# Group-norm low-half pass on GpSimd with a two-slot fp32 staging buffer, and per-half completion semaphores for spreading the softmax inverses

A Trainium2 kernel in raw Bass, reviewed for correctness before it was run.

## The reference

~~~python
import numpy as np
import jax
import jax.numpy as jnp
def _softmax(x, axis=-1):
    return jax.nn.softmax(x, axis=axis)
def _gelu(x):
    return jax.nn.gelu(x, approximate=True)
def _silu(x):
    return jax.nn.silu(x)
def _sigmoid(x):
    return jax.nn.sigmoid(x)
def _layernorm(x, axis=-1, eps=1e-5):
    m = jnp.mean(x, axis=axis, keepdims=True)
    v = jnp.var(x, axis=axis, keepdims=True)
    return (x - m) / jnp.sqrt(v + eps)
def _scatter_add(tgt, idx, src, axis=0):
    return tgt.at[idx].add(src)
def _segment_sum(src, seg, n):
    return jax.ops.segment_sum(src, seg, n)
kernel_name = 'mk_conv_seq_d1_conv_nchw512_5f3a53'
def setup_inputs(seed: int = 0):
    np.random.seed(seed)
    _w = jnp.asarray
    def _rec_inputs():
        import jax
        import jax.numpy as jnp
        _gk = jax.random.key(seed)
        x = 7.22e-05 + 1 * jax.random.normal(jax.random.fold_in(_gk, 1), (16, 512, 32, 32), jnp.float32)
        return x
    x = _rec_inputs()
    def _L0_conv_setup():
        import jax, jax.numpy as jnp
        import numpy as np
        import math
        GROUPS = 32
        EPS = 1e-05
        NUM_HEADS = 8
        def group_norm(x, gamma, beta):
            B, C, T = x.shape
            xg = x.reshape(B, GROUPS, C // GROUPS, T)
            mean = xg.mean(axis=(2, 3), keepdims=True)
            var = xg.var(axis=(2, 3), keepdims=True)
            xn = (xg - mean) * jax.lax.rsqrt(var + EPS)
            return xn.reshape(B, C, T) * gamma[None, :, None] + beta[None, :, None]
        def qkv_attention(qkv, num_heads):
            B, C3, T = qkv.shape
            split = C3 // (3 * num_heads)
            q, k, v = jnp.split(qkv, 3, axis=1)
            scale = 1.0 / math.sqrt(math.sqrt(split))
            q = (q * scale).reshape(B * num_heads, split, T)
            k = (k * scale).reshape(B * num_heads, split, T)
            v = v.reshape(B * num_heads, split, T)
            w = jnp.einsum('bct,bcs->bts', q, k)
            w = jax.nn.softmax(w.astype(jnp.float32), axis=-1).astype(w.dtype)
            out = jnp.einsum('bts,bcs->bct', w, v)
            return out.reshape(B, -1, T)
        key = jax.random.key(seed)
        ks = jax.random.split(key, 6)
        B, C, H, W = (16, 512, 32, 32)
        x = jax.random.normal(ks[0], (B, C, H, W), dtype=jnp.float32)
        gamma = jnp.ones((C,), jnp.float32)
        beta = jnp.zeros((C,), jnp.float32)
        w_qkv = jax.random.normal(ks[1], (3 * C, C), jnp.float32) * (1.0 / math.sqrt(C))
        b_qkv = jax.random.normal(ks[2], (3 * C,), jnp.float32) * 0.01
        w_proj = jax.random.normal(ks[3], (C, C), jnp.float32) * (1.0 / math.sqrt(C))
        b_proj = jax.random.normal(ks[4], (C,), jnp.float32) * 0.01
        return {'x': x, 'gamma': gamma, 'beta': beta, 'w_qkv': w_qkv, 'b_qkv': b_qkv, 'w_proj': w_proj, 'b_proj': b_proj}
    _L0_conv_all = _L0_conv_setup()
    _L0_conv_in = {k: v for k, v in _L0_conv_all.items() if k in ('gamma', 'beta', 'w_qkv', 'b_qkv', 'w_proj', 'b_proj', )}
    del _L0_conv_all
    return {
        "x": x,
        "L0_conv_gamma": _L0_conv_in["gamma"],
        "L0_conv_beta": _L0_conv_in["beta"],
        "L0_conv_w_qkv": _L0_conv_in["w_qkv"],
        "L0_conv_b_qkv": _L0_conv_in["b_qkv"],
        "L0_conv_w_proj": _L0_conv_in["w_proj"],
        "L0_conv_b_proj": _L0_conv_in["b_proj"],
    }
def reference(x, L0_conv_gamma, L0_conv_beta, L0_conv_w_qkv, L0_conv_b_qkv, L0_conv_w_proj, L0_conv_b_proj):
    import jax
    import jax.numpy as jnp
    def _L0_conv_ref(x, gamma, beta, w_qkv, b_qkv, w_proj, b_proj):
        import jax, jax.numpy as jnp
        import numpy as np
        import math
        GROUPS = 32
        EPS = 1e-05
        NUM_HEADS = 8
        def group_norm(x, gamma, beta):
            B, C, T = x.shape
            xg = x.reshape(B, GROUPS, C // GROUPS, T)
            mean = xg.mean(axis=(2, 3), keepdims=True)
            var = xg.var(axis=(2, 3), keepdims=True)
            xn = (xg - mean) * jax.lax.rsqrt(var + EPS)
            return xn.reshape(B, C, T) * gamma[None, :, None] + beta[None, :, None]
        def qkv_attention(qkv, num_heads):
            B, C3, T = qkv.shape
            split = C3 // (3 * num_heads)
            q, k, v = jnp.split(qkv, 3, axis=1)
            scale = 1.0 / math.sqrt(math.sqrt(split))
            q = (q * scale).reshape(B * num_heads, split, T)
            k = (k * scale).reshape(B * num_heads, split, T)
            v = v.reshape(B * num_heads, split, T)
            w = jnp.einsum('bct,bcs->bts', q, k)
            w = jax.nn.softmax(w.astype(jnp.float32), axis=-1).astype(w.dtype)
            out = jnp.einsum('bts,bcs->bct', w, v)
            return out.reshape(B, -1, T)
        b, c = (x.shape[0], x.shape[1])
        spatial = x.shape[2:]
        xf = x.reshape(b, c, -1)
        xn = group_norm(xf, gamma, beta)
        qkv = jnp.einsum('oc,bct->bot', w_qkv, xn) + b_qkv[None, :, None]
        h = qkv_attention(qkv, NUM_HEADS)
        h = jnp.einsum('oc,bct->bot', w_proj, h) + b_proj[None, :, None]
        return (xn + h).reshape(b, c, *spatial)
    def _gn(v, G=32, eps=1e-5):
        B_, C_, H_, W_ = v.shape
        g = v.reshape(B_, G, C_ // G, H_, W_)
        m = jnp.mean(g, axis=(2, 3, 4), keepdims=True)
        s = jnp.var(g, axis=(2, 3, 4), keepdims=True)
        return ((g - m) / jnp.sqrt(s + eps)).reshape(v.shape)
    def _ln_c(v, eps=1e-6):
        m = jnp.mean(v, axis=1, keepdims=True)
        s = jnp.var(v, axis=1, keepdims=True)
        return (v - m) / jnp.sqrt(s + eps)
    def _ln_t(v, eps=1e-5):
        m = jnp.mean(v, axis=-1, keepdims=True)
        s = jnp.var(v, axis=-1, keepdims=True)
        return (v - m) / jnp.sqrt(s + eps)
    def _to_tokens(v):
        B_, C_, H_, W_ = v.shape
        return v.reshape(B_, C_, H_ * W_).transpose(0, 2, 1)
    def _from_tokens(t, like):
        B_, C_, H_, W_ = like.shape
        return t.transpose(0, 2, 1).reshape(B_, C_, H_, W_)
    x = _L0_conv_ref(x, L0_conv_gamma, L0_conv_beta, L0_conv_w_qkv, L0_conv_b_qkv, L0_conv_w_proj, L0_conv_b_proj)
    return x
_drawn_inputs = setup_inputs
def setup_inputs(seed=0):
    import zlib
    import numpy as np
    out = dict(_drawn_inputs(seed))
    spreads = {'L0_conv_gamma': (1.0, 0.2), 'L0_conv_beta': (0.0, 0.1)}
    factors = {'L0_conv_b_qkv': 5.983, 'L0_conv_b_proj': 6.11}
    for name, (base, spread) in spreads.items():
        noise = np.random.default_rng([zlib.crc32(name.encode()), seed]).standard_normal(out[name].shape)
        drawn = base * np.exp(spread * noise) if base else spread * noise
        out[name] = jnp.asarray(drawn.astype(out[name].dtype))
    for name, factor in factors.items():
        out[name] = (out[name] * factor).astype(out[name].dtype)
    return out
~~~

## The kernel before

This version failed with a data race:

~~~text
RaceCondition: Single-core race (core 0)
WRITE(xn32) without proper synchronization with prior op READ(xn32) which is Pool instruction #18, but this WRITE is only synchronized with Pool instructions through #17.
Prior Instruction I-663 :  PL TensorTensor wait:S[xn_done]>=1 out=[dt.float16@xl_set:[[4096, 128], [1, 1024]]] in=[dt.float32@xn32_set:[[1024, 128], [1, 1024]], dt.float16@xh_set:[[4096, 128], [1, 1024]]] op=AluOpType.subtract  update:S[xl_done]++1
Current Instruction I-664 :  PL TensorScalarPtr out=[dt.float32@xn32_set:[[1024, 128], [1, 1024]]] in=[dt.float32@x_sb_set+1024:[[4096, 128], [1, 1024]], dt.float32@gn_scale_set+1:[[4, 128], [1, 1]], dt.float32@gn_shift_set+1:[[4, 128], [1, 1]]] op0=AluOpType.mult reverse0=False op1=AluOpType.add reverse1=False apply_transpose=False is_tensor_scalar_addr=False is_scalar_tensor_tensor=False is_tensor_tensor_scan=False negate_second_output=False  update:S[xn_done]++1
~~~

~~~python
import concourse.bass as bass
from concourse import mybir
from contextlib import ExitStack
B, C, T = 16, 512, 1024
HEADS, D, GROUPS, EPS = 8, 64, 32, 1e-5
P = 128
CT = C // P
PAIRS = HEADS // 2
HALF = T // 2
KT = T // P
STEPS = 2 * KT
QUARTER = HALF // 2
RING = 4
NORM_STEPS = (5, 7, 9, 11)
WS = 16.0
MS = 2048.0
def attention_block_kernel(nc, x, gamma, beta, w_qkv_t, b_qkv, w_proj_t, b_proj, out):
    f32, f16 = mybir.dt.float32, mybir.dt.float16
    ALU = mybir.AluOpType
    ACT = mybir.ActivationFunctionType
    AX = mybir.AxisListType
    x_v = x.rearrange("b (c p) t -> b p c t", p=P)
    out_v = out.rearrange("b (c p) t -> b p c t", p=P)
    wqkv_v = w_qkv_t.rearrange("(c p) o -> p c o", p=P)
    wproj_v = w_proj_t.rearrange("(c p) o -> p c o", p=P)
    ctx = ExitStack()
    with ctx:
        def sb(name, shape, dt):
            return ctx.enter_context(nc.sbuf_tensor(name, shape, dt))
        def pb(name, shape, dt):
            return ctx.enter_context(nc.psum_tensor(name, shape, dt))
        def sem(name):
            return ctx.enter_context(nc.semaphore(name))
        wq_h = sb("wq_h", [P, CT, 3 * C], f16)
        wq_l = sb("wq_l", [P, CT, 3 * C], f16)
        wp_h = sb("wp_h", [P, CT, C], f16)
        wp_l = sb("wp_l", [P, CT, C], f16)
        x_sb = sb("x_sb", [P, CT, T], f32)
        resid = sb("resid", [P, CT, T], f32)
        xh = sb("xh", [P, CT, T], f16)
        xl = sb("xl", [P, CT, T], f16)
        xn32 = sb("xn32", [P, T], f32)
        nat_h = sb("nat_h", [P, 2, T], f16)
        nat_l = sb("nat_l", [P, 2, T], f16)
        q_cross = sb("q_cross", [P, 2, 2, T], f16)
        k_cross = sb("k_cross", [P, 2, 2, T], f16)
        q_main = sb("q_main", [D + 1, 2, 2, T], f16)
        k_main = sb("k_main", [D + 1, 2, 2, T], f16)
        vh = sb("vh", [P, KT, C], f16)
        vl = sb("vl", [P, KT, C], f16)
        ones = sb("ones", [P, D], f16)
        p32 = sb("p32", [P, 2, 2, HALF], f32)
        ph = sb("ph", [P, RING, 2, HALF], f16)
        pl = sb("pl", [P, RING, 2, HALF], f16)
        sums_sb = sb("sums_sb", [P, 2, QUARTER], f32)
        inv_sum = sb("inv_sum", [P, 2, QUARTER], f32)
        inv_all = sb("inv_all", [P, 2, HALF], f32)
        att32 = sb("att32", [P, 2, HALF], f32)
        ah = sb("ah", [P, PAIRS, T], f16)
        al = sb("al", [P, PAIRS, T], f16)
        stage = sb("stage", [P, 2, T], f32)
        max_part = sb("max_part", [P, KT, 2, 2], f32)
        max_all = sb("max_all", [P, 2, KT], f32)
        max_row = sb("max_row", [2 * KT, P], f16)
        ident = sb("ident", [P, P], f32)
        group_avg = sb("group_avg", [P, P], f32)
        bq16 = sb("bq16", [P, 3 * CT], f32)
        bias_raw = sb("bias_raw", [P, 3 * CT], f32)
        bproj = sb("bproj", [P, CT], f32)
        gam = sb("gam", [P, CT], f32)
        bet = sb("bet", [P, CT], f32)
        minus_half = sb("minus_half", [P, CT], f32)
        stats = sb("stats", [P, CT, 2, 6], f32)
        mv = sb("mv", [P, CT, 2], f32)
        gmean = sb("gmean", [P, CT], f32)
        dev = sb("dev", [P, CT], f32)
        dev2 = sb("dev2", [P, CT], f32)
        chan_var = sb("chan_var", [P, CT], f32)
        var_eps = sb("var_eps", [P, CT], f32)
        rstd = sb("rstd", [P, CT], f32)
        gn_scale = sb("gn_scale", [P, CT], f32)
        mean_sc = sb("mean_sc", [P, CT], f32)
        gn_shift = sb("gn_shift", [P, CT], f32)
        resid_shift = sb("resid_shift", [P, CT], f32)
        slots = pb("slots", [P, 2, 2, HALF], f32)
        side = pb("side", [P, 2, HALF], f32)
        acc = pb("acc", [P, HALF], f32)
        sums = pb("sums", [P, HALF], f32)
        w_loaded = [sem(f"w_loaded{i}") for i in range(2)]
        small_loaded = sem("small_loaded")
        x_loaded = [sem(f"x_loaded{c}") for c in range(CT)]
        w_split_h = sem("w_split_h")
        w_split_l = sem("w_split_l")
        consts_ready = sem("consts_ready")
        rows_ready = sem("rows_ready")
        bias_ready = sem("bias_ready")
        stats_done = sem("stats_done")
        aggr_done = sem("aggr_done")
        gmean_summed = sem("gmean_summed")
        gmean_copied = sem("gmean_copied")
        dev_done = sem("dev_done")
        dev2_done = sem("dev2_done")
        chan_var_done = sem("chan_var_done")
        gvar_summed = sem("gvar_summed")
        var_eps_done = sem("var_eps_done")
        affine = sem("affine")
        xh_done = sem("xh_done")
        xn_done = sem("xn_done")
        xl_done = sem("xl_done")
        resid_done = sem("resid_done")
        qk_summed = sem("qk_summed")
        qk_hi = sem("qk_hi")
        qk_lo = sem("qk_lo")
        stacked = sem("stacked")
        v_summed = sem("v_summed")
        v_hi = sem("v_hi")
        v_lo = sem("v_lo")
        max_tile = sem("max_tile")
        max_reduced = sem("max_reduced")
        max_combined = sem("max_combined")
        max_turned = sem("max_turned")
        max_scaled = sem("max_scaled")
        max_stacked = sem("max_stacked")
        scored = sem("scored")
        exp_done = sem("exp_done")
        ph_done = sem("ph_done")
        pl_done = sem("pl_done")
        pv_done = sem("pv_done")
        half_read = sem("half_read")
        inv_done = sem("inv_done")
        inv_spread = sem("inv_spread")
        att_scaled = sem("att_scaled")
        att_biased = sem("att_biased")
        att_hi = sem("att_hi")
        att_lo = sem("att_lo")
        proj_summed = sem("proj_summed")
        out_ready = sem("out_ready")
        out_stored = [sem(f"out_stored{i}") for i in range(2)]
        block = ctx.enter_context(nc.Block())
        STACKED = 12 * 16
        SPREAD = 8 * 16
        def raw_w(c):
            flat = resid[:, 2 * (c % 2):2 * (c % 2) + 2, :].rearrange("p a t -> p (a t)")
            return flat[:, 0:3 * C], flat[:, 3 * C:4 * C]
        def two_banks(t):
            return t.rearrange("p a t -> p (a t)")
        @block.sync
        def _(sp):
            sp.dma_start(bias_raw[:, :], b_qkv).then_inc(small_loaded, 16)
            sp.dma_start(bproj[:, :], b_proj).then_inc(small_loaded, 16)
            sp.dma_start(gam[:, :], gamma).then_inc(small_loaded, 16)
            sp.dma_start(bet[:, :], beta).then_inc(small_loaded, 16)
            for c in range(CT):
                sp.dma_start(x_sb[:, c, :], x_v[0, :, c, :]).then_inc(x_loaded[c], 16)
            for c in range(CT):
                if c >= 2:
                    sp.wait_ge(w_split_l, 2 * (c - 1))
                sp.dma_start(raw_w(c)[0], wqkv_v[:, c, :]).then_inc(w_loaded[c % 2], 16)
                sp.dma_start(raw_w(c)[1], wproj_v[:, c, :]).then_inc(w_loaded[c % 2], 16)
            def stack_pair(g, par):
                sp.wait_ge(qk_lo, 2 * g + 2)
                for dst, row, src, qk in ((q_cross, 0, nat_h, 0), (q_cross, D, nat_l, 0),
                                          (k_cross, 0, nat_l, 1), (k_cross, D, nat_h, 1),
                                          (q_main, 0, nat_h, 0), (k_main, 0, nat_h, 1)):
                    for h in range(2):
                        sp.dma_start(dst[row:row + D, par, h, :], src[h * D:(h + 1) * D, qk, :]).then_inc(stacked, 16)
            def stack_max(g, par):
                sp.wait_ge(max_scaled, g + 1)
                for h in range(2):
                    sp.dma_start(q_main[D:D + 1, par, h, :].rearrange("o (n t) -> o n t", t=P),
                                 max_row[h * KT:(h + 1) * KT, :]).then_inc(max_stacked, 16)
            def spread_inverses(g):
                for u in range(2):
                    sp.wait_ge(inv_done, 2 * g + u + 1)
                    for h in range(2):
                        for q in range(2):
                            for k in range(2):
                                src = 32 * (2 * h + q)
                                dst = 32 * (2 * h + k)
                                sp.dma_start(inv_all[dst:dst + 32, u, q * QUARTER:(q + 1) * QUARTER],
                                             inv_sum[src:src + 32, u, :]).then_inc(inv_spread, 16)
            def store_out(b):
                for j in range(CT):
                    sp.wait_ge(out_ready, CT * b + j + 1)
                    sp.dma_start(out_v[b, :, j, :], stage[:, j % 2, :]).then_inc(out_stored[j % 2], 16)
            def turn(b, before, after, p, first, last):
                g = b * PAIRS + p
                stack_max(g, p % 2)
                if not (first and p == 0):
                    spread_inverses(g - 1)
                if p == 0 and not first:
                    store_out(before)
                if not (last and p == PAIRS - 1):
                    if not (first and p == 0):
                        sp.wait_ge(scored, STEPS * g)
                    stack_pair(g + 1, (p + 1) % 2)
                if p == 1 and not last:
                    for c in range(CT):
                        sp.wait_ge(resid_done, CT * b + c + 1)
                        sp.dma_start(x_sb[:, c, :], x_v[after, :, c, :]).then_inc(x_loaded[c], 16)
            stack_pair(0, 0)
            for p in range(PAIRS):
                turn(0, None, 1, p, True, False)
            with sp.Fori(1, B - 1) as b:
                before, after = sp.snap(b - 1), sp.snap(b + 1)
                for p in range(PAIRS):
                    turn(b, before, after, p, False, False)
            for p in range(PAIRS):
                turn(B - 1, B - 2, None, p, False, True)
            spread_inverses(B * PAIRS - 1)
            store_out(B - 1)
            for i in range(2):
                sp.wait_ge(out_stored[i], 16 * CT // 2 * B)
        @block.gpsimd
        def _(pool):
            nc.gpsimd.memset(ident[:, :], 0.0).then_inc(consts_ready, 1)
            pool.wait_ge(consts_ready, 1)
            nc.gpsimd.affine_select(out=ident[:, :], in_=ident[:, :], compare_op=ALU.not_equal, fill=1.0,
                                    base=0, pattern=[[-1, P]], channel_multiplier=1).then_inc(consts_ready, 1)
            n = C // GROUPS
            nc.gpsimd.memset(group_avg[:, :], 1.0 / n).then_inc(consts_ready, 1)
            pool.wait_ge(consts_ready, 3)
            ga = group_avg[:, :].rearrange("p (g j) -> p g j", j=n)
            nc.gpsimd.affine_select(out=ga, in_=ga, compare_op=ALU.is_ge, fill=0.0,
                                    base=0, pattern=[[-n, P // n], [0, n]], channel_multiplier=1).then_inc(consts_ready, 1)
            pool.wait_ge(consts_ready, 4)
            nc.gpsimd.affine_select(out=ga, in_=ga, compare_op=ALU.is_ge, fill=0.0,
                                    base=n - 1, pattern=[[n, P // n], [0, n]], channel_multiplier=-1).then_inc(consts_ready, 1)
            nc.gpsimd.memset(minus_half[:, :], -0.5).then_inc(consts_ready, 1)
            pool.wait_ge(small_loaded, 64)
            pool.wait_ge(consts_ready, 6)
            def group_norm(nb):
                tt = nc.gpsimd.tensor_tensor
                pool.wait_ge(var_eps_done, nb + 1)
                tt(rstd[:, :], var_eps[:, :], minus_half[:, :], ALU.pow).then_inc(affine, 1)
                pool.wait_ge(affine, 5 * nb + 1)
                tt(gn_scale[:, :], rstd[:, :], gam[:, :], ALU.mult).then_inc(affine, 1)
                pool.wait_ge(affine, 5 * nb + 2)
                tt(mean_sc[:, :], gmean[:, :], gn_scale[:, :], ALU.mult).then_inc(affine, 1)
                pool.wait_ge(affine, 5 * nb + 3)
                tt(gn_shift[:, :], bet[:, :], mean_sc[:, :], ALU.subtract).then_inc(affine, 1)
                pool.wait_ge(affine, 5 * nb + 4)
                tt(resid_shift[:, :], gn_shift[:, :], bproj[:, :], ALU.add).then_inc(affine, 1)
                for c in range(CT):
                    nc.gpsimd.tensor_scalar(xn32[:, :], x_sb[:, c, :], gn_scale[:, c:c + 1], gn_shift[:, c:c + 1],
                                            ALU.mult, ALU.add).then_inc(xn_done, 1)
                    pool.wait_ge(xh_done, CT * nb + c + 1)
                    pool.wait_ge(xn_done, CT * nb + c + 1)
                    tt(xl[:, c, :], xn32[:, :], xh[:, c, :], ALU.subtract).then_inc(xl_done, 1)
            def finish_pair(g, p):
                tt = nc.gpsimd.tensor_tensor
                for u in range(2):
                    n = 2 * g + u
                    pool.wait_ge(inv_spread, SPREAD * (n + 1))
                    tt(att32[:, u, :], att32[:, u, :], inv_all[:, u, :], ALU.mult).then_inc(att_scaled, 1)
                for u in range(2):
                    pool.wait_ge(att_hi, 2 * g + u + 1)
                    tt(al[:, p, u * HALF:(u + 1) * HALF], att32[:, u, :], ah[:, p, u * HALF:(u + 1) * HALF],
                       ALU.subtract).then_inc(att_lo, 1)
            def turn(b, p, first, last):
                if not (first and p == 0):
                    finish_pair(b * PAIRS + p - 1, (p - 1) % PAIRS)
                if p == 2 and not last:
                    group_norm(b + 1)
            group_norm(0)
            for p in range(PAIRS):
                turn(0, p, True, False)
            with pool.Fori(1, B - 1) as b:
                for p in range(PAIRS):
                    turn(b, p, False, False)
            for p in range(PAIRS):
                turn(B - 1, p, False, True)
            finish_pair(B * PAIRS - 1, PAIRS - 1)
        @block.scalar
        def _(act):
            def normalise(nb, c):
                if c == 0:
                    act.wait_ge(affine, 5 * (nb + 1))
                    act.wait_ge(qk_summed, 2 * PAIRS * nb)
                nc.scalar.activation(xh[:, c, :], x_sb[:, c, :], ACT.Identity, bias=gn_shift[:, c:c + 1],
                                     scale=gn_scale[:, c:c + 1]).then_inc(xh_done, 1)
            def make_residual(b, c):
                nc.scalar.activation(resid[:, c, :], x_sb[:, c, :], ACT.Identity, bias=resid_shift[:, c:c + 1],
                                     scale=gn_scale[:, c:c + 1]).then_inc(resid_done, 1)
            def qk_high(g, i, p, first=False):
                if i == 0 and not first:
                    act.wait_ge(stacked, STACKED * g)
                    act.wait_ge(max_tile, STEPS * g)
                act.wait_ge(qk_summed, 2 * g + i + 1)
                src = slots[:, 0, :, :] if i == 0 else side[:, :, :]
                nc.scalar.activation(nat_h[:, i, :], two_banks(src), ACT.Identity,
                                     bias=bq16[:, i * CT + p:i * CT + p + 1]).then_inc(qk_hi, 1)
            def v_high(b):
                for j in range(KT // 2):
                    act.wait_ge(v_summed, 4 * b + j + 1)
                    nc.scalar.activation(vh[:, 2 * j:2 * j + 2, :], slots[:, j % 2, :, :], ACT.Copy).then_inc(v_hi, 1)
            def numerators(g, s):
                n = g * STEPS + s
                act.wait_ge(scored, n + 1)
                if s >= 2:
                    act.wait_ge(pl_done, n - 1)
                nc.scalar.activation(p32[:, s % 2, :, :], slots[:, s % 2, :, :], ACT.Exp,
                                     scale=1.0 / MS).then_inc(exp_done, 1)
                act.wait_ge(exp_done, n + 1)
                if s >= RING:
                    act.wait_ge(pv_done, n - RING + 1)
                nc.scalar.activation(ph[:, s % RING, :, :], p32[:, s % 2, :, :], ACT.Copy).then_inc(ph_done, 1)
            def read_half(g, u, first=False):
                act.wait_ge(pv_done, g * STEPS + (u + 1) * KT)
                if not first:
                    act.wait_ge(att_lo, 2 * g)
                nc.scalar.activation(att32[:, u, :], acc[:, :], ACT.Copy)
                nc.scalar.activation(sums_sb[:, u, :], sums[:, 0:QUARTER], ACT.Copy).then_inc(half_read, 1)
            def finish_pair(g, p):
                for u in range(2):
                    act.wait_ge(att_scaled, 2 * g + u + 1)
                    nc.scalar.activation(att32[:, u, :], att32[:, u, :], ACT.Identity,
                                         bias=bq16[:, 2 * CT + p:2 * CT + p + 1]).then_inc(att_biased, 1)
                    act.wait_ge(att_biased, 2 * g + u + 1)
                    nc.scalar.activation(ah[:, p, u * HALF:(u + 1) * HALF], att32[:, u, :], ACT.Copy).then_inc(att_hi, 1)
            def turn(b, p, first, last):
                g = b * PAIRS + p
                has_next = not (last and p == PAIRS - 1)
                if has_next:
                    qk_high(g + 1, 0, (p + 1) % PAIRS)
                if not (first and p == 0):
                    read_half(g - 1, 1, first=first and p == 1)
                if p == 0:
                    v_high(b)
                    if not first:
                        finish_pair(g - 1, PAIRS - 1)
                if p == 1:
                    if not first:
                        act.wait_ge(out_ready, CT * b)
                    for c in range(CT):
                        make_residual(b, c)
                numerators(g, 0)
                numerators(g, 1)
                if has_next:
                    qk_high(g + 1, 1, (p + 1) % PAIRS)
                if p == 1:
                    act.wait_ge(proj_summed, CT * b)
                if p > 0:
                    finish_pair(g - 1, p - 1)
                for s in range(2, STEPS):
                    numerators(g, s)
                    if s == KT + 1:
                        read_half(g, 0, first=first and p == 0)
                    if p == 2 and not last and s in NORM_STEPS:
                        normalise(b + 1, NORM_STEPS.index(s))
            for c in range(CT):
                normalise(0, c)
            for c in range(CT):
                act.wait_ge(w_loaded[c % 2], 32 * (c // 2 + 1))
                nc.scalar.activation(wq_h[:, c, :], raw_w(c)[0], ACT.Copy, scale=WS).then_inc(w_split_h, 1)
                nc.scalar.activation(wp_h[:, c, :], raw_w(c)[1], ACT.Copy, scale=WS).then_inc(w_split_h, 1)
            act.wait_ge(bias_ready, 1)
            qk_high(0, 0, 0, first=True)
            qk_high(0, 1, 0)
            act.wait_ge(w_split_l, 2 * CT)
            for p in range(PAIRS):
                turn(0, p, True, False)
            with act.Fori(1, B - 1) as b:
                for p in range(PAIRS):
                    turn(b, p, False, False)
            for p in range(PAIRS):
                turn(B - 1, p, False, True)
            read_half(B * PAIRS - 1, 1)
            finish_pair(B * PAIRS - 1, PAIRS - 1)
        @block.vector
        def _(dve):
            nc.vector.memset(ones[:, :], 1.0).then_inc(rows_ready, 1)
            nc.vector.memset(k_main[D:D + 1, :, :, :], MS).then_inc(rows_ready, 1)
            dve.wait_ge(small_loaded, 64)
            nc.vector.tensor_scalar(bq16[:, :], bias_raw[:, :], WS, None, ALU.mult).then_inc(bias_ready, 1)
            def gn_stats(nb):
                for c in range(CT):
                    dve.wait_ge(x_loaded[c], 16 * (nb + 1))
                    for a in range(2):
                        nc.vector.bn_stats(stats[:, c, a, :], x_sb[:, c, a * HALF:(a + 1) * HALF]).then_inc(stats_done, 1)
            def gn_aggregate():
                for c in range(CT):
                    nc.vector.bn_aggr(mv[:, c, :], stats[:, c, :, :].rearrange("p a s -> p (a s)")).then_inc(aggr_done, 1)
            def gn_center(nb):
                dve.wait_ge(gmean_summed, nb + 1)
                nc.vector.tensor_copy(gmean[:, :], acc[:, 0:CT]).then_inc(gmean_copied, 1)
                dve.wait_ge(gmean_copied, nb + 1)
                nc.vector.tensor_tensor(dev[:, :], mv[:, :, 0], gmean[:, :], ALU.subtract).then_inc(dev_done, 1)
                dve.wait_ge(dev_done, nb + 1)
                nc.vector.tensor_tensor(dev2[:, :], dev[:, :], dev[:, :], ALU.mult).then_inc(dev2_done, 1)
                dve.wait_ge(dev2_done, nb + 1)
                nc.vector.tensor_tensor(chan_var[:, :], dev2[:, :], mv[:, :, 1], ALU.add).then_inc(chan_var_done, 1)
            def gn_var(nb):
                dve.wait_ge(gvar_summed, nb + 1)
                nc.vector.tensor_scalar(var_eps[:, :], acc[:, 0:CT], EPS, None, ALU.add).then_inc(var_eps_done, 1)
            def qk_low(g, i, p):
                dve.wait_ge(qk_hi, 2 * g + i + 1)
                src = slots[:, 0, :, :] if i == 0 else side[:, :, :]
                nc.vector.scalar_tensor_tensor(
                    out=nat_l[:, i, :], in0=two_banks(src), scalar=bq16[:, i * CT + p:i * CT + p + 1],
                    in1=nat_h[:, i, :], op0=ALU.add, op1=ALU.subtract).then_inc(qk_lo, 1)
            def v_low(b):
                for j in range(KT // 2):
                    dve.wait_ge(v_hi, 4 * b + j + 1)
                    nc.vector.tensor_tensor(vl[:, 2 * j:2 * j + 2, :], slots[:, j % 2, :, :], vh[:, 2 * j:2 * j + 2, :],
                                            ALU.subtract).then_inc(v_lo, 1)
            def max_reduce(g, m):
                dve.wait_ge(max_tile, g * STEPS + m + 1)
                nc.vector.tensor_reduce(max_part[:, m // 2, m % 2, :], side[:, :, :], axis=AX.X,
                                        op=ALU.max).then_inc(max_reduced, 1)
            def max_finish(g, first=False):
                dve.wait_ge(max_reduced, (g + 1) * STEPS)
                nc.vector.tensor_tensor(max_all[:, :, :].rearrange("p h n -> p n h"), max_part[:, :, 0, :],
                                        max_part[:, :, 1, :], ALU.max).then_inc(max_combined, 1)
                dve.wait_ge(max_turned, g + 1)
                if not first:
                    dve.wait_ge(max_stacked, 32 * g)
                nc.vector.tensor_scalar(max_row[:, :], side[0:2 * KT, 0, 0:P], -1.0 / MS, None,
                                        ALU.mult).then_inc(max_scaled, 1)
            def low_numerators(g, s):
                n = g * STEPS + s
                dve.wait_ge(ph_done, n + 1)
                if s >= RING:
                    dve.wait_ge(pv_done, n - RING + 1)
                nc.vector.tensor_tensor(pl[:, s % RING, :, :], p32[:, s % 2, :, :], ph[:, s % RING, :, :],
                                        ALU.subtract).then_inc(pl_done, 1)
            def invert(g, u, first=False):
                dve.wait_ge(half_read, 2 * g + u + 1)
                if not first:
                    dve.wait_ge(inv_spread, SPREAD * 2 * g)
                nc.vector.reciprocal(inv_sum[:, u, :], sums_sb[:, u, :]).then_inc(inv_done, 1)
            def project(b, first=False):
                for j in range(CT):
                    dve.wait_ge(proj_summed, CT * b + j + 1)
                    if j >= 2 or not first:
                        dve.wait_ge(out_stored[j % 2], 16 * (CT // 2 * b + j // 2))
                    if j == 0:
                        dve.wait_ge(resid_done, CT * (b + 1))
                    nc.vector.scalar_tensor_tensor(
                        out=stage[:, j % 2, :], in0=two_banks(slots[:, j % 2, :, :]),
                        scalar=1.0 / (WS * WS), in1=resid[:, j, :], op0=ALU.mult, op1=ALU.add).then_inc(out_ready, 1)
            def turn(b, p, first, last):
                g = b * PAIRS + p
                has_next = not (last and p == PAIRS - 1)
                start = first and p == 0
                max_reduce(g, STEPS - 2)
                max_reduce(g, STEPS - 1)
                max_finish(g, first=start)
                if has_next:
                    qk_low(g + 1, 0, (p + 1) % PAIRS)
                if not start:
                    invert(g - 1, 0, first=first and p == 1)
                    invert(g - 1, 1, first=first and p == 1)
                if p == 0:
                    v_low(b)
                    if not first:
                        project(b - 1, first=isinstance(b, int) and b == 1)
                if p == 2 and not last:
                    gn_stats(b + 1)
                low_numerators(g, 0)
                if p == 2 and not last:
                    dve.wait_ge(stats_done, 2 * CT * (b + 2))
                low_numerators(g, 1)
                if p == 2 and not last:
                    gn_aggregate()
                if has_next:
                    qk_low(g + 1, 1, (p + 1) % PAIRS)
                if p == 2 and not last:
                    gn_center(b + 1)
                for s in range(2, STEPS):
                    if has_next:
                        max_reduce(g + 1, s - 2)
                    if p == 2 and not last and s == 2:
                        gn_var(b + 1)
                    low_numerators(g, s)
            gn_stats(0)
            dve.wait_ge(stats_done, 2 * CT)
            gn_aggregate()
            gn_center(0)
            gn_var(0)
            dve.wait_ge(bias_ready, 1)
            for c in range(CT):
                dve.wait_ge(w_split_h, 2 * c + 2)
                nc.vector.scalar_tensor_tensor(out=wq_l[:, c, :], in0=raw_w(c)[0], scalar=WS, in1=wq_h[:, c, :],
                                               op0=ALU.mult, op1=ALU.subtract).then_inc(w_split_l, 1)
                nc.vector.scalar_tensor_tensor(out=wp_l[:, c, :], in0=raw_w(c)[1], scalar=WS, in1=wp_h[:, c, :],
                                               op0=ALU.mult, op1=ALU.subtract).then_inc(w_split_l, 1)
            qk_low(0, 0, 0)
            qk_low(0, 1, 0)
            for m in range(STEPS - 2):
                max_reduce(0, m)
            for p in range(PAIRS):
                turn(0, p, True, False)
            with dve.Fori(1, B - 1) as b:
                for p in range(PAIRS):
                    turn(b, p, False, False)
            for p in range(PAIRS):
                turn(B - 1, p, False, True)
            invert(B * PAIRS - 1, 0)
            invert(B * PAIRS - 1, 1)
            project(B - 1)
        @block.tensor
        def _(pe):
            mm = nc.tensor.matmul
            pe.wait_ge(consts_ready, 6)
            pe.wait_ge(rows_ready, 2)
            def gn_group_mean(nb):
                pe.wait_ge(aggr_done, CT * (nb + 1))
                mm(acc[:, 0:CT], group_avg[:, :], mv[:, :, 0], start=True, stop=True).then_inc(gmean_summed, 1)
            def gn_group_var(nb):
                pe.wait_ge(chan_var_done, nb + 1)
                mm(acc[:, 0:CT], group_avg[:, :], chan_var[:, :], start=True, stop=True).then_inc(gvar_summed, 1)
            def three(bank, parts):
                last = None
                terms = [(w[i], m[j]) for w, m in parts for i, j in ((0, 0), (0, 1), (1, 0))]
                for t, (w, m) in enumerate(terms):
                    last = mm(bank, w, m, start=t == 0, stop=t == len(terms) - 1)
                return last
            def qk_project(i, a, p):
                cols = slice(i * C + p * P, i * C + (p + 1) * P)
                half = slice(a * HALF, (a + 1) * HALF)
                bank = slots[:, 0, a, :] if i == 0 else side[:, a, :]
                last = three(bank, [((wq_h[:, c, cols], wq_l[:, c, cols]), (xh[:, c, half], xl[:, c, half]))
                                    for c in range(CT)])
                if a == 1:
                    last.then_inc(qk_summed, 1)
            def v_project(b, free):
                for j in range(KT // 2):
                    if j < 2:
                        free(j)
                    else:
                        pe.wait_ge(v_lo, 4 * b + j - 1)
                    for a in range(2):
                        pos = slice((2 * j + a) * P, (2 * j + a + 1) * P)
                        last = three(slots[:, j % 2, a, :], [((xh[:, c, pos], xl[:, c, pos]),
                                                              (wq_h[:, c, 2 * C:3 * C], wq_l[:, c, 2 * C:3 * C]))
                                                             for c in range(CT)])
                    last.then_inc(v_summed, 1)
            def max_pass(g, m):
                if m == 0:
                    pe.wait_ge(qk_lo, 2 * g + 2)
                else:
                    pe.wait_ge(max_reduced, g * STEPS + m)
                q0, k0 = (m // 2) * P, (m % 2) * HALF
                for h in range(2):
                    last = mm(side[:, h, :], nat_h[h * D:(h + 1) * D, 0, q0:q0 + P],
                              nat_h[h * D:(h + 1) * D, 1, k0:k0 + HALF], start=True, stop=True)
                last.then_inc(max_tile, 1)
            def max_turn(g):
                pe.wait_ge(max_combined, g + 1)
                nc.tensor.transpose(side[0:2 * KT, 0, 0:P], max_all[:, :, :].rearrange("p h n -> p (h n)"),
                                    ident[:, :]).then_inc(max_turned, 1)
            def score(g, par, s):
                if s >= 2:
                    pe.wait_ge(exp_done, g * STEPS + s - 1)
                u, st = s // KT, s % KT
                keys, queries = slice(st * P, (st + 1) * P), slice(u * HALF, (u + 1) * HALF)
                for h in range(2):
                    mm(slots[:, s % 2, h, :], k_cross[:, par, h, keys], q_cross[:, par, h, queries], start=True, stop=False)
                    last = mm(slots[:, s % 2, h, :], k_main[:, par, h, keys], q_main[:, par, h, queries], start=False, stop=True)
                last.then_inc(scored, 1)
            def weigh(g, p, s):
                u, st = s // KT, s % KT
                pe.wait_ge(pl_done, g * STEPS + s + 1)
                for i, (v, m) in enumerate(((vh, ph), (vl, ph), (vh, pl))):
                    for h in range(2):
                        c0 = p * P + h * D
                        mm(acc[h * D:(h + 1) * D, :], v[:, st, c0:c0 + D], m[:, s % RING, h, :],
                           start=st == 0 and i == 0, stop=st == KT - 1 and i == 2)
            def add_up(s):
                st = s % KT
                for i, m in enumerate((ph, pl)):
                    for h in range(2):
                        for q in range(2):
                            row = 32 * (2 * h + q)
                            last = mm(sums[row:row + 32, 0:QUARTER], ones[:, 0:32],
                                      m[:, s % RING, h, q * QUARTER:(q + 1) * QUARTER],
                                      start=st == 0 and i == 0, stop=st == KT - 1 and i == 1)
                last.then_inc(pv_done, 1)
            def project(b, free):
                for j in range(CT):
                    if j == 0:
                        pe.wait_ge(att_lo, 2 * PAIRS * (b + 1))
                    if j < 2:
                        free(j)
                    else:
                        pe.wait_ge(out_ready, CT * b + j - 1)
                    cols = slice(j * P, (j + 1) * P)
                    for a in range(2):
                        half = slice(a * HALF, (a + 1) * HALF)
                        last = three(slots[:, j % 2, a, :], [((wp_h[:, c, cols], wp_l[:, c, cols]),
                                                              (ah[:, c, half], al[:, c, half])) for c in range(PAIRS)])
                    last.then_inc(proj_summed, 1)
            def end_pair(g, p):
                for s in (STEPS - 2, STEPS - 1):
                    weigh(g, p, s)
                for s in (STEPS - 2, STEPS - 1):
                    add_up(s)
            def turn(b, p, first, last):
                g = b * PAIRS + p
                has_next = not (last and p == PAIRS - 1)
                start = first and p == 0
                max_pass(g, STEPS - 2)
                if has_next:
                    if p == PAIRS - 1:
                        pe.wait_ge(xl_done, CT * (b + 2))
                    if not start:
                        pe.wait_ge(exp_done, STEPS * g - 1)
                    qk_project(0, 0, (p + 1) % PAIRS)
                max_pass(g, STEPS - 1)
                if has_next:
                    qk_project(0, 1, (p + 1) % PAIRS)
                max_turn(g)
                if not start:
                    end_pair(g - 1, (p - 1) % PAIRS)
                if p == 0:
                    def slot_for_v(j):
                        if j == 0:
                            pe.wait_ge(qk_lo, 2 * (g + 1) + 1)
                        elif not start:
                            pe.wait_ge(exp_done, STEPS * g)
                    v_project(b, slot_for_v)
                if has_next:
                    pe.wait_ge(max_scaled, g + 1)
                    qk_project(1, 0, (p + 1) % PAIRS)
                if p == 0 and not first:
                    project(b - 1, lambda j: pe.wait_ge(v_lo, 4 * b + 3 + j))
                pe.wait_ge(stacked, STACKED * (g + 1))
                pe.wait_ge(max_stacked, 32 * (g + 1))
                if p == 0:
                    pe.wait_ge(v_lo, 4 * (b + 1))
                    if not first:
                        pe.wait_ge(out_ready, CT * b)
                elif has_next:
                    pe.wait_ge(qk_lo, 2 * (g + 1) + 1)
                    pe.wait_ge(exp_done, STEPS * g)
                else:
                    pe.wait_ge(exp_done, STEPS * g)
                score(g, p % 2, 0)
                score(g, p % 2, 1)
                if has_next:
                    qk_project(1, 1, (p + 1) % PAIRS)
                if p == 2 and not last:
                    pe.wait_ge(half_read, 2 * g)
                    gn_group_mean(b + 1)
                for s in range(2, STEPS, 2):
                    score(g, p % 2, s)
                    score(g, p % 2, s + 1)
                    if has_next:
                        max_pass(g + 1, s - 2)
                    if p == 2 and not last and s == 2:
                        gn_group_var(b + 1)
                        pe.wait_ge(var_eps_done, b + 2)
                    if s == 2 and not start:
                        pe.wait_ge(half_read, 2 * g)
                    if s == KT + 2:
                        pe.wait_ge(half_read, 2 * g + 1)
                    weigh(g, p, s - 2)
                    weigh(g, p, s - 1)
                    if has_next:
                        max_pass(g + 1, s - 1)
                    add_up(s - 2)
                    add_up(s - 1)
            gn_group_mean(0)
            gn_group_var(0)
            pe.wait_ge(w_split_l, 2 * CT)
            pe.wait_ge(xl_done, CT)
            pe.wait_ge(var_eps_done, 1)
            for i in range(2):
                for a in range(2):
                    qk_project(i, a, 0)
            for m in range(STEPS - 2):
                max_pass(0, m)
            pe.wait_ge(qk_lo, 2)
            for p in range(PAIRS):
                turn(0, p, True, False)
            with pe.Fori(1, B - 1) as b:
                for p in range(PAIRS):
                    turn(b, p, False, False)
            for p in range(PAIRS):
                turn(B - 1, p, False, True)
            g_end = B * PAIRS
            end_pair(g_end - 1, PAIRS - 1)
            project(B - 1, lambda j: pe.wait_ge(exp_done, STEPS * g_end - 1 + j))
def kernel(**inputs):
    import numpy as _np
    import concourse.bacc as _bacc
    from concourse import mybir as _mybir
    from concourse.bass_utils import run_bass_kernel_spmd as _run
    nc = _bacc.Bacc("TRN2", target_bir_lowering=False, num_devices=1)
    f = {k: _np.asarray(v) for k, v in inputs.items()}
    laid_out = {
        "x": f["x"].reshape(B, C, T),
        "gamma": f["L0_conv_gamma"].reshape(-1, P).T,
        "beta": f["L0_conv_beta"].reshape(-1, P).T,
        "w_qkv_t": _np.ascontiguousarray(f["L0_conv_w_qkv"].T),
        "b_qkv": f["L0_conv_b_qkv"].reshape(-1, P).T,
        "w_proj_t": _np.ascontiguousarray(f["L0_conv_w_proj"].T),
        "b_proj": f["L0_conv_b_proj"].reshape(-1, P).T,
    }
    arrays, args = {}, []
    for name, a in laid_out.items():
        a = _np.ascontiguousarray(a)
        arrays[name] = a
        args.append(nc.dram_tensor(name, a.shape, _mybir.dt.from_np(a.dtype), kind="ExternalInput").ap())
    y = nc.dram_tensor("y", (B, C, T), _mybir.dt.float32, kind="ExternalOutput").ap()
    attention_block_kernel(nc, *args, y)
    r = _run(nc, [arrays], core_ids=[0])
    return r.results[0]["y"].reshape(f["x"].shape)
~~~

## The change

The fp32 normalised row that GpSimd keeps for the high/low fp16 split gets two slots. The full-precision pass for one channel tile can then run ahead of the subtraction for the tile before it, and a wait on `xl_done` frees each slot. The inverse row sums are copied across partitions by DMA under one semaphore per query half, so a wait counts only the eight transfers of its own half. Everything else in the attention block keeps its schedule.

~~~diff
--- before.py
+++ after.py
@@ -38,9 +38,9 @@
         x_sb = sb("x_sb", [P, CT, T], f32)
         resid = sb("resid", [P, CT, T], f32)
         xh = sb("xh", [P, CT, T], f16)
         xl = sb("xl", [P, CT, T], f16)
-        xn32 = sb("xn32", [P, T], f32)
+        xn32 = sb("xn32", [P, 2, T], f32)
         nat_h = sb("nat_h", [P, 2, T], f16)
         nat_l = sb("nat_l", [P, 2, T], f16)
         q_cross = sb("q_cross", [P, 2, 2, T], f16)
         k_cross = sb("k_cross", [P, 2, 2, T], f16)
@@ -127,9 +127,9 @@
         pl_done = sem("pl_done")
         pv_done = sem("pv_done")
         half_read = sem("half_read")
         inv_done = sem("inv_done")
-        inv_spread = sem("inv_spread")
+        inv_spread = [sem(f"inv_spread{u}") for u in range(2)]
         att_scaled = sem("att_scaled")
         att_biased = sem("att_biased")
         att_hi = sem("att_hi")
         att_lo = sem("att_lo")
@@ -177,9 +177,9 @@
                             for k in range(2):
                                 src = 32 * (2 * h + q)
                                 dst = 32 * (2 * h + k)
                                 sp.dma_start(inv_all[dst:dst + 32, u, q * QUARTER:(q + 1) * QUARTER],
-                                             inv_sum[src:src + 32, u, :]).then_inc(inv_spread, 16)
+                                             inv_sum[src:src + 32, u, :]).then_inc(inv_spread[u], 16)
             def store_out(b):
                 for j in range(CT):
                     sp.wait_ge(out_ready, CT * b + j + 1)
                     sp.dma_start(out_v[b, :, j, :], stage[:, j % 2, :]).then_inc(out_stored[j % 2], 16)
@@ -230,8 +230,10 @@
             pool.wait_ge(small_loaded, 64)
             pool.wait_ge(consts_ready, 6)
             def group_norm(nb):
                 tt = nc.gpsimd.tensor_tensor
+                if not isinstance(nb, int) or nb > 0:
+                    pool.wait_ge(xl_done, CT * nb)
                 pool.wait_ge(var_eps_done, nb + 1)
                 tt(rstd[:, :], var_eps[:, :], minus_half[:, :], ALU.pow).then_inc(affine, 1)
                 pool.wait_ge(affine, 5 * nb + 1)
                 tt(gn_scale[:, :], rstd[:, :], gam[:, :], ALU.mult).then_inc(affine, 1)
@@ -240,19 +242,28 @@
                 pool.wait_ge(affine, 5 * nb + 3)
                 tt(gn_shift[:, :], bet[:, :], mean_sc[:, :], ALU.subtract).then_inc(affine, 1)
                 pool.wait_ge(affine, 5 * nb + 4)
                 tt(resid_shift[:, :], gn_shift[:, :], bproj[:, :], ALU.add).then_inc(affine, 1)
-                for c in range(CT):
-                    nc.gpsimd.tensor_scalar(xn32[:, :], x_sb[:, c, :], gn_scale[:, c:c + 1], gn_shift[:, c:c + 1],
+                def full(c):
+                    nc.gpsimd.tensor_scalar(xn32[:, c % 2, :], x_sb[:, c, :], gn_scale[:, c:c + 1], gn_shift[:, c:c + 1],
                                             ALU.mult, ALU.add).then_inc(xn_done, 1)
+                def low(c):
                     pool.wait_ge(xh_done, CT * nb + c + 1)
                     pool.wait_ge(xn_done, CT * nb + c + 1)
-                    tt(xl[:, c, :], xn32[:, :], xh[:, c, :], ALU.subtract).then_inc(xl_done, 1)
+                    if c:
+                        pool.wait_ge(xl_done, CT * nb + c)
+                    tt(xl[:, c, :], xn32[:, c % 2, :], xh[:, c, :], ALU.subtract).then_inc(xl_done, 1)
+                full(0)
+                full(1)
+                low(0)
+                for c in range(1, CT):
+                    low(c)
+                    if c + 1 < CT:
+                        full(c + 1)
             def finish_pair(g, p):
                 tt = nc.gpsimd.tensor_tensor
                 for u in range(2):
-                    n = 2 * g + u
-                    pool.wait_ge(inv_spread, SPREAD * (n + 1))
+                    pool.wait_ge(inv_spread[u], SPREAD * (g + 1))
                     tt(att32[:, u, :], att32[:, u, :], inv_all[:, u, :], ALU.mult).then_inc(att_scaled, 1)
                 for u in range(2):
                     pool.wait_ge(att_hi, 2 * g + u + 1)
                     tt(al[:, p, u * HALF:(u + 1) * HALF], att32[:, u, :], ah[:, p, u * HALF:(u + 1) * HALF],
@@ -426,9 +437,9 @@
                                         ALU.subtract).then_inc(pl_done, 1)
             def invert(g, u, first=False):
                 dve.wait_ge(half_read, 2 * g + u + 1)
                 if not first:
-                    dve.wait_ge(inv_spread, SPREAD * 2 * g)
+                    dve.wait_ge(inv_spread[u], SPREAD * g)
                 nc.vector.reciprocal(inv_sum[:, u, :], sums_sb[:, u, :]).then_inc(inv_done, 1)
             def project(b, first=False):
                 for j in range(CT):
                     dve.wait_ge(proj_summed, CT * b + j + 1)
~~~

## The check

The check is the build for the chip, then a run in the instruction-level simulator with its race detector on. The run must end, and the outputs must be finite and agree with the reference within bounds. The ways it can end:

A. it passes
B. a data race: two accesses to the same memory (SBUF, PSUM or DRAM) that nothing orders, a PSUM bank conflict among them
C. a semaphore race: a wait that different increments can meet, or an increment or clear that is not ordered with a wait and can change what the wait sees
D. deadlock or hang: instructions wait on each other for ever, whether the build finds the cycle, the simulator stops, or the run times out
E. NaN or inf turns up in an output or on the way
F. wrong values: finite, but they differ from the reference by more than the check allows
G. a read of memory that was never written or still holds another tile's data, or an access out of bounds
H. the build refuses the kernel: no space, an operand or instruction that the hardware rules do not allow, or a check of the builder such as low-precision accumulation
I. the chip stops the program with an error

## The review, before the run

**`xn32` (the reported race).** GpSimd is both writer and reader. The order is full(0), full(1), low(0), low(1), full(2), low(2), full(3), low(3).
- full(2) rewrites slot 0, last read by low(0). low(1) has already passed `pool.wait_ge(xl_done, CT * nb + c)` with c=1.
- full(3) rewrites slot 1 after low(2) waited for the count that low(1) brings.
- The old error text, "synchronized … through #17", shows that a wait on one Pool instruction also covers later ones. A wait carried by low(c) therefore covers the full(c+1) behind it.
- Reads follow writes through `xn_done >= CT*nb+c+1`. full(1) may already be in flight at low(0)'s wait, but one engine raises that semaphore in order.
- Across batches, `pool.wait_ge(xl_done, CT * nb)` covers low(2) and low(3). It also covers the same-engine reuse of `rstd`, `gn_scale`, `mean_sc` and `gn_shift`. It is skipped only for nb=0; a loop expression takes the wait.

**`x_sb`, `gn_scale`, `gn_shift`.** The next x load waits for `resid_done`. ACT got there through `qk_summed`, and PE had waited `xl_done >= CT*(b+2)` one batch earlier. GpSimd's reads are therefore finished. The next `gn_scale` write follows `var_eps_done`, which descends from that load.

**`xh`/`xl` overwrite.** `normalise` waits `qk_summed >= 2*PAIRS*nb`, i.e. 8 per batch. The eighth arrives in turn p=2 before step 5. The v projection is earlier in PE order.

**`inv_spread[u]`.** Eight DMAs of 16 give 128 = SPREAD per pair and half.
- DVE waits `SPREAD * g` before rewriting `inv_sum[:, u]`, so pair g's copies cannot start until pair g-1's have landed. GpSimd waits `SPREAD*(g+1)`. No other half can fill the count, and all three users were converted.
- `inv_all[:, u]` is rewritten after half_read(g), which follows `att_lo >= 2*g`. GpSimd has finished pair g-1 by then.

**Other shared-count DMAs.** `stacked` is 12×16 and `max_stacked` 2×16 per pair. Each next group starts only after the previous total was observed, by ACT's `stacked` wait and DVE's `max_stacked` wait. `out_stored` and `w_loaded` are split by slot and gated likewise.

**Rings.** `p32` is freed by `pl_done >= n-1`, and `ph`/`pl` by `pv_done >= n-3`. Steps 0–3 of a pair are covered by `read_half(g-1, 1)`, which waits for `pv_done` to reach 16g.

**PSUM.** 4+2+1+1 = 8 banks.
- `slots[0]` is freed by `exp_done >= 16g-1`, then `qk_lo`.
- `slots[1]` is freed by `exp_done >= 16g`, or by `v_lo`/`out_ready`.
- `side` is freed by `max_reduced`, `max_scaled` and `qk_lo`.
- `acc` and `sums` are freed by `half_read` at 2g and 2g+1, and `acc` by `var_eps_done` around the statistics.
- Groups open together in `acc` or `sums` use different quadrants, which the Trainium skill's PSUM page allows.

**Progress.** low(0..3) need ACT's normalise at steps 5, 7, 9 and 11. ACT's normalise waits there for `affine`, which is complete before full(0), and for the `qk_summed` count above, which has arrived by then. At p=2 PE waits for `var_eps_done`; DVE reaches `gn_var` after max_reduce(g+1,0), whose max_pass(g+1,0) PE issued earlier. At p=0 the chain inverse → spread → scale → `att_lo` → project → store is acyclic, because SP issues the spread before store_out.

**Space.** `xn32` grows by 4 KiB. The tensors sum to 211,040 bytes per partition. The Trainium skill's SBUF page gives about 208 KiB usable, 212,992 bytes. With 32-byte padding the total is about 211,300, leaving some 1.7 KB. Semaphores number 56.

**Numerics.** Scores carry 256·q·k, and MS = 2048 = 256·8 supplies the 1/8 scale. The fp16-rounded maximum cancels in the ratio. Projection is divided by WS². Bias and residual match the reference. Row 64 of `k_main`, all of `inv_all` and `sums[:, 0:256]` are written before they are read.

**Least trust.** The old run stopped at Pool's nineteenth instruction, so the steady-state loop rests on long transitive chains that its report says nothing about. The SBUF margin is second.

A 79%, B 7%, C 3%, D 3%, E 1%, F 2%, G 1%, H 4%, I 0%.

Forecast: A

## The result

The version passed the check.

## Why

The one fault that a run shows is the old single `xn32`. The report pairs I-663 with I-664. I-663 writes `xl_set` at offset 0, so it is the c=0 subtraction. I-664 reads `x_sb_set+1024` and `gn_scale_set+1`, so it is the c=1 normalisation. Between them the old loop had no wait on `xl_done`, so nothing showed that the read of `xn32` had ended when the next write began.

**`xn32` within a batch.** The new order is full(0), full(1), low(0), low(1), full(2), low(2), full(3), low(3).
- full(2) writes slot 0, which low(0) read. low(1) stands in front of it and waits `pool.wait_ge(xl_done, CT * nb + c)` with c=1, which is low(0)'s increment.
- full(3) writes slot 1, which low(1) read. low(2) in front of it waits for the second increment.
- Neither full(2) nor full(3) has a wait of its own. The race detector accepted them, so the wait passed earlier on Pool covers them.

In the new order, two slots alone would not have been enough. Without the `if c:` wait, full(2) would follow low(0) on the same engine with nothing showing that low(0) was done, which is the old fault one tile later (not run).

**`xn32` across batches.** `pool.wait_ge(xl_done, CT * nb)` covers low(2) and low(3) of the batch before. The test `not isinstance(nb, int) or nb > 0` keeps that wait inside the `Fori` loop. A second chain reaches the same point: PE waited on `xl_done` before the work that leads to `var_eps_done`. Whether the added wait is needed is not run.

**`xl`.** low(c) waits `xh_done >= CT*nb+c+1`, and ACT's first `normalise` of the batch waited `qk_summed >= 2*PAIRS*nb`. That is eight per batch, so the last projection to read the old `xl` is finished.

**`inv_spread`.** DVE issues the two reciprocals of a pair one after the other, so the copies of both halves can be in flight together. Under one semaphore, the wait for half 0 at `SPREAD * (n + 1)` could be met partly by half 1's engine increments. The Trainium skill's "DMA: Bandwidth & Descriptors" describes this hazard for two transfers that share a semaphore.

With one semaphore per half, eight copies of 16 make 128 per pair. GpSimd waits for 128·(g+1) and DVE waits for 128·g before it rewrites `inv_sum[:, u]`, so pair g's copies cannot begin before pair g−1's are counted. Had DVE kept `SPREAD * 2 * g` on the split semaphore, it would have waited at g=1 for 256 where only 128 had been issued, and hung (not run).

**Space.** The tensors come to 211,040 bytes per partition after `xn32` doubled. The build accepted that.

**Not settled.** The old run stopped at its first race, so it says nothing about `inv_spread`. Both changes were tested together. The pass shows that they suffice for this check. It does not show which of the added waits are necessary, or that the old shared semaphore would have been reported.

## On a chip

No run on a chip is shown. The pass leaves open how far the chip's own `ACT.Exp` and the `ALU.pow` behind `rstd` differ from the simulator's. This rests on the code alone; nothing shown measures either.

## The review in hindsight

The forecast was right. The deciding step was to write out the actual Pool order and match each rewrite of a slot to a wait already passed: "low(1) has already passed `pool.wait_ge(xl_done, CT * nb + c)` with c=1", and the same for full(3). It also took from the old report that a wait carried by one Pool instruction holds for those behind it. I-664 shows no wait of its own and is still called synchronized through #17. The pass of full(2) and full(3) agrees with that reading.

The review counted `inv_spread[u]` on all three sides, SP, GpSimd and DVE, which is where a wait left at its old target would have hung (not run). Its byte sum and semaphore count both hold when added up again.

One phrase goes further than its evidence. "Pool's nineteenth instruction" is an inference: of the two accesses the report numbers the read, as #18, and gives the write no number. Nothing in the forecast rested on it.

## What to carry to other kernels

When a buffer gets a second slot to cure a race, write out the instruction order and find, for each rewrite of a slot, the wait that proves the last read of that slot has ended, even when reader and writer are the same engine. A second slot moves the hazard further along; a wait or an explicit drain that stands before the rewrite and covers the last read is what removes it. When a shared DMA semaphore is split, recompute the target of every wait on it and check it against the increments that each new semaphore really receives.
